# A change to a kernel

A Trainium2 kernel in raw Bass. Each change is traced through the code before it is run; then its result is given, and at the end why.

## The inputs

From the reference program:

~~~python
kernel_name = 'mk_adj_resnorm_d2_adj_r2_6af5ce'
_drawn_inputs = setup_inputs
def setup_inputs(seed: int=0):
    np.random.seed(seed)
    _w = jnp.asarray
    def _rec_inputs():
        import jax
        import jax.numpy as jnp
        _gk = jax.random.key(seed)
        x = -0.000929 + 1 * jax.random.normal(jax.random.fold_in(_gk, 1), (8, 2048, 64), jnp.float32)
        _a = jax.random.bernoulli(jax.random.fold_in(_gk, 2), 0.00390625, (8, 2048, 2048))
        _a = jnp.logical_or(_a, jnp.swapaxes(_a, -1, -2))
        _a = jnp.logical_or(_a, jnp.eye(2048, dtype=bool))
        _af = _a.astype(jnp.float32)
        _af = _af * jax.random.uniform(jax.random.fold_in(_gk, 3), (8, 2048, 2048), jnp.float32, 0.05, 1)
        adj = _af
        return (x, adj)
    x, adj = _rec_inputs()
    def _L0_gnn_setup():
        import jax, jax.numpy as jnp
        import numpy as np
        B, N, C, R = (4, 2048, 64, 16)
        EPS = 1e-12
        key = jax.random.key(seed)
        k_x, k_w, k_u = jax.random.split(key, 3)
        x = jax.random.normal(k_x, (B, N, C), dtype=jnp.float32)
        W = jax.random.uniform(k_w, (B, N, N), dtype=jnp.float32)
        U = 0.01 * jax.random.normal(k_u, (N, R), dtype=jnp.float32)
        w_scale = jnp.asarray(1.0, dtype=jnp.float32)
        return {'x': x, 'W': W, 'U': U, 'w_scale': w_scale}
    _L0_gnn_all = _L0_gnn_setup()
    _L0_gnn_in = {k: v for k, v in _L0_gnn_all.items() if k in ('U', 'w_scale')}
    del _L0_gnn_all
    def _L1_gnn_setup():
        import jax, jax.numpy as jnp
        import numpy as np
        B, N, F_IN, F_OUT = (128, 256, 64, 64)
        key = jax.random.key(seed)
        k1, k2, k3, k4 = jax.random.split(key, 4)
        stdv = 1.0 / np.sqrt(F_OUT)
        inp = jax.random.normal(k1, (B, N, F_IN), dtype=jnp.float32)
        adj = jax.random.uniform(k2, (B, N, N), dtype=jnp.float32)
        weight = jax.random.uniform(k3, (F_IN, F_OUT), minval=-stdv, maxval=stdv, dtype=jnp.float32)
        bias = jax.random.uniform(k4, (F_OUT,), minval=-stdv, maxval=stdv, dtype=jnp.float32)
        return {'input': inp, 'adj': adj, 'weight': weight, 'bias': bias}
    _L1_gnn_all = _L1_gnn_setup()
    _L1_gnn_in = {k: v for k, v in _L1_gnn_all.items() if k in ('weight', 'bias')}
    del _L1_gnn_all
    return {'x': x, 'adj': adj, 'L0_gnn_U': _L0_gnn_in['U'], 'L0_gnn_w_scale': _L0_gnn_in['w_scale'], 'L1_gnn_weight': _L1_gnn_in['weight'], 'L1_gnn_bias': _L1_gnn_in['bias']}
def setup_inputs(seed=0):
    import zlib
    import numpy as np
    out = dict(_drawn_inputs(seed))
    spreads = {}
    factors = {'L0_gnn_U': 64.0}
    for name, (base, spread) in spreads.items():
        noise = np.random.default_rng([zlib.crc32(name.encode()), seed]).standard_normal(out[name].shape)
        drawn = base * np.exp(spread * noise) if base else spread * noise
        out[name] = jnp.asarray(drawn.astype(out[name].dtype))
    for name, factor in factors.items():
        out[name] = (out[name] * factor).astype(out[name].dtype)
    return out
~~~

## The kernel

This version passes the check below.

~~~python
from contextlib import ExitStack
import concourse.bass as bass
from concourse import mybir
F32 = mybir.dt.float32
BF16 = mybir.dt.bfloat16
I32 = mybir.dt.int32
ALU = mybir.AluOpType
ACT = mybir.ActivationFunctionType
AX_X = mybir.AxisListType.X
P = 128
CHUNK = 4
CW = CHUNK * P
DEG_EPS = 1e-12
LN_EPS = 1e-5
LEFT_PARTS = (0, 0, 0, 1, 1, 1, 2, 2)
RIGHT_PARTS = (0, 1, 2, 0, 1, 2, 0, 1)
EARLY = 4
IN_MIX = 2
LEAD = 8
BEHIND = (2, 2, 2, 2, 2, 1, 1, 2, 2, 1, 1, 0)
BY_ONES = 2
FIRST = 4
IN_TURN = 3
SUMS_AHEAD = 7
KT = 8
Z_ORDER = (2, 3, 1, 0)
ROOT_GUESS = 0x5F3759DF
ROOT_ROUNDS = 3
ROOT_STEPS = 2 + 3 * ROOT_ROUNDS
DEG_STEPS = 3 + ROOT_STEPS
N0_STEPS = 8 + ROOT_STEPS
Y_READ = 1
N1_STEPS = 7 + ROOT_STEPS
def build_chunks(T):
    return [(j, g, list(range(CHUNK * g, min(CHUNK * g + CHUNK, j + 1)))) for j in range(T) for g in range(j // CHUNK + 1)]
def diagonal(i):
    return ("diagonal", i, list(range(i + 1, CHUNK * (i // CHUNK) + CHUNK)))
def above(g, i):
    return ("above", i, list(range(CHUNK * g, CHUNK * g + CHUNK)))
def mix_plan():
    def diagonals(i):
        return ("turn", [[diagonal(i), diagonal(i + 2)], [diagonal(i + 1), diagonal(i + 5)],
                         [diagonal(i + 4), diagonal(i + 6)]])
    def turn(*units):
        return ("turn", [[above(g, i)] for g, i in units])
    return [diagonals(0),
            ("rows", 0, [8, 9, 10]),
            ("weight",), turn((1, 0), (1, 1), (1, 2)), ("turn_out",),
            ("rows", 0, [11, 12, 13, 4]),
            turn((1, 3), (2, 0), (3, 0)),
            ("rows", 0, [5, 6, 7, 14]),
            turn((2, 1), (3, 1), (2, 2)),
            ("rows", 0, [0, 1, 2, 3, 15]),
            ("rows", 1, [0]),
            diagonals(8),
            ("turn_y",),
            ("rows", 1, [1]),
            turn((3, 2), (2, 3), (3, 3)),
            ("rows", 1, [12, 2]),
            turn((2, 4), (3, 4), (2, 5)),
            ("rows", 1, [13, 3]),
            turn((3, 5), (2, 6), (3, 6)),
            ("rows", 1, [14, 4]),
            turn((2, 7), (3, 7), (3, 8)),
            ("rows", 1, [5, 6]),
            turn((3, 9), (3, 10), (3, 11)),
            ("rows", 1, [7]), ("piece", 0), ("rows", 1, [8]), ("piece", 1),
            ("build", [0, 1, 2], [0, 1]),
            ("rows", 1, [9, 10]),
            ("build", [3], [2, 3]),
            ("rows", 1, [11, 15])]
def chunk_groups(chunks):
    return [list(range(c, c + 3)) for c in range(FIRST, len(chunks), 3)]
def window_plan(T, chunks):
    n = IN_MIX + LEAD
    groups = chunk_groups(chunks)
    plan = [("piece", IN_MIX), ("turn", 0)] + [("piece", k) for k in range(IN_MIX + 1, n)]
    for group, behind in zip(groups, BEHIND):
        plan += [("chunk", c) for c in group] + [("gate", c) for c in group]
        for _ in range(behind):
            plan.append(("piece", n))
            n += 1
    return plan, n
def graph_layers(nc, x, adj, u, w_scale, weight, bias, out):
    B, N, C = x.shape
    R = u.shape[1]
    T = N // P
    G = T // CHUNK
    chunks = build_chunks(T)
    NCH = len(chunks)
    plan_of_mix = mix_plan()
    entries = [entry for step in plan_of_mix if step[0] == "turn" for entry in step[1]]
    units = [unit for entry in entries for unit in entry]
    fulls = [unit for unit in units if unit[0] == "above"]
    NE, NU, NF = len(entries), len(units), len(fulls)
    done_by = [sum(len(entry) for entry in entries[:e + 1]) for e in range(NE)]
    unit_at = {(unit[1], unit[2][0] // CHUNK): n for n, unit in enumerate(units)}
    tile_at = {(unit[1], unit[2][0] // CHUNK): n for n, unit in enumerate(fulls)}
    PHASES = G // 2
    HALF = T // PHASES
    spread_order = list(range(EARLY, HALF)) + [0] + list(range(HALF, T)) + list(range(1, EARLY))
    next_order = [row for row in spread_order if row >= EARLY]
    pieces = [(m, h) for m in spread_order for h in range(G // 2)]
    NP = len(pieces)
    ONES_FROM = T - BY_ONES
    SUMMED = sum(1 for j, g, _ in chunks if 0 < j < ONES_FROM and CHUNK * g < j)
    first_of_row = {}
    for c, (j, _, _) in enumerate(chunks):
        first_of_row.setdefault(j, c)
    adj_rows = adj.rearrange("b (r p) n -> b r p n", p=P)
    x_tiles = x.rearrange("b (t p) c -> b p t c", p=P)
    out_tiles = out.rearrange("b (t p) c -> b p t c", p=P)
    def place(row, par):
        return row if row >= EARLY or par == 0 else T + row
    def loads(row, b, t, n):
        again = row // HALF + 1
        return 16 * ((1 + again) * (b if row >= EARLY else t) + (1 if n == 1 else 1 + again))
    with ExitStack() as ctx:
        def sb(name, shape, dt=F32):
            return ctx.enter_context(nc.sbuf_tensor(name, shape, dt))
        def pb(name, shape, dt=F32):
            return ctx.enter_context(nc.psum_tensor(name, shape, dt))
        def sem(name):
            return ctx.enter_context(nc.semaphore(name))
        rows = sb("rows", [P, T + EARLY, N])
        xs = sb("xs", [P, 2, T, C])
        shared = sb("shared", [P, N])
        z = shared[:, 0:T * C].rearrange("p (t c) -> p t c", c=C)
        u_left = sb("u_left", [P, N], BF16)
        u_right = sb("u_right", [P, N], BF16)
        kt_more = sb("kt_more", [P, KT - 2, CW])
        kt = [shared[:, T * C:T * C + CW], shared[:, T * C + CW:T * C + 2 * CW]] + [kt_more[:, k, :] for k in range(KT - 2)]
        yt = sb("yt", [P, 2, CW])
        ut = sb("ut", [P, G // 2, CW])
        sums = sb("sums", [P, CW])
        square = sb("square", [P, T, C])
        part = square[:, HALF:2 * HALF]
        ident = sb("ident", [P, P])
        ident_b = sb("ident_b", [P, P], BF16)
        ones = sb("ones", [P, 32])
        weight2 = sb("weight2", [P, P])
        bias_b = sb("bias_b", [P, 1, C])
        scale_b = sb("scale_b", [P, 1])
        row_sums = sb("row_sums", [P, T, G])
        row_sum = sb("row_sum", [P, T])
        deg = sb("deg", [P, T])
        deg_fix = sb("deg_fix", [P, T])
        d = sb("d", [P, T])
        d_out = sb("d_out", [P, T])
        n0_mean = sb("n0_mean", [P, HALF])
        n0_var = sb("n0_var", [P, HALF])
        n0_fix = sb("n0_fix", [P, HALF])
        n0_inv = sb("n0_inv", [P, HALF])
        n1_mean = sb("n1_mean", [P, T])
        n1_var = sb("n1_var", [P, T])
        n1_fix = sb("n1_fix", [P, T])
        n1_inv = sb("n1_inv", [P, T])
        zero = sb("zero", [P, 1])
        warm = sb("warm", [P, 1])
        ps_a = pb("ps_a", [P, 2, CW])
        ps_t = pb("ps_t", [P, 2, CW])
        ps_o = pb("ps_o", [P, 2, CW])
        ps_c = pb("ps_c", [P, CW])
        ps_v = pb("ps_v", [P, CW])
        u_in = rows[:, T + 2, 0:T * R].rearrange("p (t r) -> p t r", r=R)
        u_rest = rows[:, T + 2, 512:512 + T * R].rearrange("p (t r) -> p t r", r=R)
        u_rest2 = rows[:, T + 2, 1024:1024 + T * R].rearrange("p (t r) -> p t r", r=R)
        u_part = rows[:, T + 2, 1536:1536 + 3 * T * R // 2].bitcast(BF16).rearrange("p (s t r) -> p s t r", s=3, r=R)
        u_stack = rows[:, T + 3, :].bitcast(BF16).rearrange("p (e t s r) -> p e t s r", e=2, t=T, r=R)
        adj_in = [sem(f"adj_in{r}") for r in range(T + EARLY)]
        square_in = [sem(f"square_in{g}") for g in range(G)]
        zero_set = sem("zero_set")
        x_in = [sem("x_in0"), sem("x_in1")]
        u_in_done = sem("u_in_done")
        const_in = sem("const_in")
        ident_0 = sem("ident_0")
        ident_1 = sem("ident_1")
        weight_zero = sem("weight_zero")
        const_set = sem("const_set")
        u_split = sem("u_split")
        left_stacked = sem("left_stacked")
        u_turned = sem("u_turned")
        u_ready = sem("u_ready")
        gate_ready = sem("gate_ready")
        gate_done = sem("gate_done")
        flip_ready = sem("flip_ready")
        sum_done = sem("sum_done")
        acc_step = sem("acc_step")
        sums_zero = sem("sums_zero")
        k_done = sem("k_done")
        col_ready = sem("col_ready")
        col_out = sem("col_out")
        col_turned = sem("col_turned")
        deg_step = sem("deg_step")
        z_ready = sem("z_ready")
        scale_done = sem("scale_done")
        kt_ready = sem("kt_ready")
        kt_done = sem("kt_done")
        kt_used = sem("kt_used")
        y_ready = sem("y_ready")
        y_out = sem("y_out")
        y_turned = sem("y_turned")
        n0_step = sem("n0_step")
        x1_ready = sem("x1_ready")
        row_used = sem("row_used")
        u_out = sem("u_out")
        half_spread = sem("half_spread")
        o_ready = sem("o_ready")
        o_out = sem("o_out")
        f_ready = sem("f_ready")
        n1_step = sem("n1_step")
        n1_read = sem("n1_read")
        out_ready = sem("out_ready")
        stored = sem("stored")
        def by_node(a):
            return a.rearrange("q (p t) -> q p t", t=T)
        turn_banks = [ps_t[:, 0, :], ps_t[:, 1, :], ps_c[:, :]]
        def gate_bank(c):
            if c < FIRST:
                return (ps_a[:, 0, :], ps_v[:, :])[c % 2]
            return (ps_a[:, 0, :], ps_a[:, 1, :], ps_v[:, :])[(c - FIRST) % 3]
        def by_tile(ps, half):
            return ps[:, half, :].bitcast(BF16).rearrange("q (t p) -> q p t", t=T // 2)
        block = ctx.enter_context(nc.Block())
        @block.sync
        def _(sp):
            def load_row(b, t, par, row):
                sp.dma_start(rows[:, place(row, par), :], adj_rows[b, row]).then_inc(adj_in[place(row, par)], 16)
            def store(b, par):
                sp.wait_ge(out_ready, b + 1)
                sp.dma_start(out_tiles[b], xs[:, par]).then_inc(stored, 16)
            def behind_the_mix(b, t, par, spread_before=True, last=False):
                if not last:
                    if spread_before:
                        sp.wait_ge(row_used, T * b)
                    else:
                        sp.wait_ge(u_ready, 4)
                    for row in range(EARLY):
                        load_row(b + 1, t + par, 1 - par, row)
                if spread_before:
                    store(b - 1, 1 - par)
                sp.wait_ge(y_ready, PHASES * b + 1)
                for row in range(CHUNK, HALF):
                    load_again(b, par, row, 0, HALF)
                for row in range(CHUNK):
                    load_again(b, par, row, 0, CHUNK)
                for g in (2, 3):
                    sp.wait_ge(kt_ready, NE * b + last_turned(g, HALF))
                    for row in range(CHUNK * g, CHUNK * g + CHUNK):
                        load_again(b, par, row, 0, HALF)
                if not last:
                    load_next(b, t, par, 0)
                sp.wait_ge(y_ready, PHASES * b + PHASES)
                for k, row in enumerate(range(HALF, T, 2)):
                    for near in (row, row + 1):
                        load_again(b, par, near, HALF, CHUNK * (near // CHUNK + 1))
                    if not last and k < IN_TURN:
                        load_next(b, t, par, 1 + k)
            def last_turned(g, before):
                return 1 + max(e for e, entry in enumerate(entries) for _, i, cols in entry
                               if i < before and cols[0] // CHUNK == g)
            def load_again(b, par, row, lo, hi):
                sp.dma_start(rows[:, place(row, par), lo * P:hi * P], adj_rows[b, row][:, lo * P:hi * P]).then_inc(
                    adj_in[place(row, par)], 16)
            def load_next(b, t, par, n):
                row = next_order[n]
                sp.wait_ge(row_used, T * b + spread_order.index(row) + 1)
                load_row(b + 1, t + par, 1 - par, row)
            def behind_the_spread(b, t, par, spread_before=True):
                for n in range(1 + IN_TURN, T - EARLY):
                    load_next(b, t, par, n)
                if spread_before:
                    sp.wait_ge(stored, 16 * b)
                sp.dma_start(xs[:, 1 - par], x_tiles[b + 1]).then_inc(x_in[1 - par], 16)
            sp.dma_start(u_in, u.rearrange("(p t) r -> p t r", p=P)).then_inc(u_in_done, 16)
            for g in range(G):
                for row in range(CHUNK * g):
                    sp.dma_start(rows[:, row, g * CW:(g + 1) * CW],
                                 adj_rows[0, row][:, g * CW:(g + 1) * CW]).then_inc(square_in[g], 16)
                for row in range(CHUNK * g, CHUNK * g + CHUNK):
                    load_again(0, 0, row, 0, CHUNK * (g + 1))
            sp.wait_ge(weight_zero, 1)
            for q in range(2):
                half = slice(C * q, C * q + C)
                sp.dma_start(weight2[half, half], weight).then_inc(const_in, 16)
            sp.dma_start(bias_b[:, 0, :], bias.partition_broadcast(P)).then_inc(const_in, 16)
            sp.dma_start(scale_b[:, :], w_scale.partition_broadcast(P)).then_inc(const_in, 16)
            sp.dma_start(xs[:, 0], x_tiles[0]).then_inc(x_in[0], 16)
            behind_the_mix(0, 0, 0, spread_before=False)
            behind_the_spread(0, 0, 0, spread_before=False)
            for t in range(B // 2 - 1):
                behind_the_mix(2 * t + 1, t, 1)
                behind_the_spread(2 * t + 1, t, 1)
                behind_the_mix(2 * t + 2, t + 1, 0)
                behind_the_spread(2 * t + 2, t + 1, 0)
            behind_the_mix(B - 1, B // 2 - 1, 1, last=True)
            for h in range(G // 2):
                tiles = slice(h * T // 2, (h + 1) * T // 2)
                sp.wait_ge(out_ready, B + h)
                sp.dma_start(out_tiles[B - 1][:, tiles], xs[:, 0, tiles]).then_inc(stored, 16)
            sp.wait_ge(stored, 16 * (B + 1))
        @block.gpsimd
        def _(pool):
            pool.memset(ident[:, :], 0.0).then_inc(ident_0, 1)
            pool.memset(shared[:, :], 0.0).then_inc(sums_zero, 1)
            pool.wait_ge(ident_0, 1)
            pool.affine_select(out=ident[:, :], in_=ident[:, :], compare_op=ALU.not_equal, fill=1.0, base=0,
                               pattern=[[-1, P]], channel_multiplier=1).then_inc(ident_1, 1)
            def column_sums(b, par):
                base = SUMMED * b
                pool.wait_ge(sums_zero, b + 1)
                n = 0
                for c, (j, g, blocks) in enumerate(chunks):
                    w = P * len([i for i in blocks if i < j])
                    if j >= ONES_FROM or not w:
                        continue
                    pool.wait_ge(k_done, NCH * b + c + 1)
                    if n:
                        pool.wait_ge(acc_step, base + n)
                    acc = shared[:, g * CW:g * CW + w]
                    pool.tensor_tensor(acc, acc, rows[:, place(j, par), g * CW:g * CW + w], ALU.add).then_inc(acc_step, 1)
                    n += 1
            column_sums(0, 0)
            column_sums(1, 1)
            for t in range(B // 2 - 1):
                column_sums(2 * t + 2, 0)
                column_sums(2 * t + 3, 1)
        @block.tensor
        def _(pe):
            def build_chunk(b, t, par, c):
                j, g, blocks = chunks[c]
                w = P * len(blocks)
                bank = turn_banks[c % 3]
                if b == 0 and j % CHUNK == 0 and j and g == 0:
                    pe.wait_ge(square_in[j // CHUNK], 16 * j)
                if first_of_row[j] == c:
                    pe.wait_ge(adj_in[place(j, par)], loads(j, b, t, 1))
                if c >= 3:
                    pe.wait_ge(sum_done, NCH * b + c - 2)
                elif b > 0:
                    pe.wait_ge(kt_done, NU * (b - 1) + done_by[NE - 3 + c])
                for k, i in enumerate(blocks):
                    last = pe.transpose(bank[:, k * P:(k + 1) * P],
                                        rows[:, place(i, par), j * P:(j + 1) * P], ident[:, :])
                last.then_inc(flip_ready, 1)
            def gate_chunk(b, c):
                j, g, blocks = chunks[c]
                w = P * len(blocks)
                if c in (2, 3, 4):
                    pe.wait_ge(k_done, NCH * b + c - 1)
                elif c >= 6:
                    pe.wait_ge(k_done, NCH * b + c - 2)
                if b > 0:
                    if c == 0:
                        pe.wait_ge(y_out, PHASES * (b - 1) + 1)
                    elif c == 1:
                        pe.wait_ge(n0_step, N0_STEPS * PHASES * (b - 1) + Y_READ)
                    elif c == 5:
                        pe.wait_ge(y_out, PHASES * b)
                    elif c == 6:
                        pe.wait_ge(n0_step, N0_STEPS * (PHASES * b - 1) + Y_READ)
                pe.matmul(gate_bank(c)[:, 0:w], u_left[:, j * P:(j + 1) * P], u_right[:, g * CW:g * CW + w],
                          start=True, stop=True).then_inc(gate_ready, 1)
            def column_sums(b, par, j):
                if j == ONES_FROM:
                    pe.wait_ge(acc_step, SUMMED * (b + 1))
                    pe.wait_ge(sum_done, NCH * (b + 1))
                    for g in range(G):
                        pe.matmul(ps_c[32 * g:32 * g + 32, :], ones[:, :], shared[:, g * CW:(g + 1) * CW],
                                  start=True, stop=False, skip_group_check=True)
                for g in range(G):
                    w = min(CW, (j - CHUNK * g) * P)
                    pe.wait_ge(k_done, NCH * b + first_of_row[j] + g + 1)
                    last = pe.matmul(ps_c[32 * g:32 * g + 32, 0:w], ones[:, :],
                                     rows[:, place(j, par), g * CW:g * CW + w],
                                     start=False, stop=(j == T - 1), skip_group_check=True)
                if j == T - 1:
                    last.then_inc(col_ready, 1)
            def turn_sums(b):
                pe.wait_ge(col_out, b + 1)
                pe.wait_ge(k_done, NCH * (b + 1))
                if b > 0:
                    pe.wait_ge(n0_step, N0_STEPS * PHASES * b)
                for k in range(CHUNK):
                    last = pe.transpose(ps_v[:, k * P:(k + 1) * P], sums[:, k * P:(k + 1) * P], ident[:, :])
                last.then_inc(col_turned, 1)
            def turn_k(b, par, e):
                if e < 2:
                    pe.wait_ge(k_done, NCH * b + NCH)
                elif e == 2:
                    pe.wait_ge(col_out, b + 1)
                else:
                    pe.wait_ge(kt_done, NU * b + done_by[e - 3])
                lane = 0
                for _, i, cols in entries[e]:
                    for j in cols:
                        last = pe.transpose(turn_banks[e % 3][:, lane * P:(lane + 1) * P],
                                            rows[:, place(j, par), i * P:(i + 1) * P], ident[:, :])
                        lane += 1
                last.then_inc(kt_ready, 1)
            def product(b, par, phase, i, first):
                if phase == 0:
                    pe.wait_ge(z_ready, G * b + Z_ORDER.index(i // CHUNK) + 1)
                for half in range(2):
                    g = 2 * phase + half
                    if (i, g) in unit_at:
                        pe.wait_ge(kt_done, NU * b + unit_at[i, g] + 1)
                    if (i, g) in tile_at:
                        moving = kt[tile_at[i, g] % KT][:, :]
                    else:
                        moving = rows[:, place(i, par), g * CW:(g + 1) * CW]
                    last = pe.matmul(ps_a[C * half:C * half + C, phase, :], z[:, i], moving,
                                     start=first, stop=True, skip_group_check=True)
                    if (i, g) in tile_at:
                        last.then_inc(kt_used, 1)
                return last
            def mix_batch(b, par, spread_before):
                e, began = len(plan_of_mix[0][1]), -1
                for step in plan_of_mix[1:]:
                    if step[0] == "turn":
                        for _ in step[1]:
                            turn_k(b, par, e)
                            e += 1
                    elif step[0] == "rows":
                        phase = step[1]
                        if began >= 0 and phase != began:
                            last.then_inc(y_ready, 1)
                        for i in step[2]:
                            last = product(b, par, phase, i, phase != began)
                            began = phase
                    elif step[0] == "turn_y":
                        turn_y(b, 0)
                    elif step[0] == "piece":
                        piece(b, b // 2, par, step[1])
                    elif step[0] == "build":
                        if b < B - 1:
                            for c in step[1]:
                                build_chunk(b + 1, b // 2 + par, 1 - par, c)
                            for c in step[2]:
                                gate_chunk(b + 1, c)
                    elif spread_before:
                        for h in range(G // 2):
                            (times_weight if step[0] == "weight" else turn_out)(b - 1, h)
                last.then_inc(y_ready, 1)
            def turn_y(b, phase):
                pe.wait_ge(y_out, PHASES * b + phase + 1)
                if phase == 0:
                    pe.wait_ge(scale_done, b + 1)
                else:
                    pe.wait_ge(n0_step, N0_STEPS * (PHASES * b + phase - 1) + Y_READ)
                    if b < B - 1:
                        pe.wait_ge(k_done, NCH * (b + 1) + FIRST)
                for k in range(CHUNK):
                    last = pe.transpose(ps_v[:, k * P:(k + 1) * P], yt[:, phase, k * P:(k + 1) * P], ident[:, :])
                last.then_inc(y_turned, 1)
            def piece(b, t, par, n):
                m, h = pieces[n]
                final = T - 1 if b == B - 1 else spread_order[-1]
                if n == 0 and b > 0:
                    pe.wait_ge(n1_read, 2 * b)
                if h == 0 or b == B - 1:
                    pe.wait_ge(x1_ready, PHASES * b + m // HALF + 1)
                    pe.wait_ge(adj_in[place(m, par)], loads(m, b, t, 2))
                for q in range(2):
                    g = 2 * h + q
                    last = pe.matmul(ps_o[C * q:C * q + C, h, :], xs[:, par, m, :],
                                     rows[:, place(m, par), g * CW:(g + 1) * CW],
                                     start=(m == spread_order[0]), stop=(m == final), skip_group_check=True)
                if b == B - 1 and m == final:
                    last.then_inc(half_spread, 1)
                elif h == G // 2 - 1:
                    last.then_inc(row_used, 1)
            def times_weight(b, h):
                pe.wait_ge(u_out, 2 * b + h + 1)
                pe.wait_ge(const_in, 64)
                pe.matmul(ps_o[:, h, :], weight2[:, :], ut[:, h, :], start=True, stop=True,
                          skip_group_check=True).then_inc(o_ready, 1)
            def turn_out(b, h):
                pe.wait_ge(o_out, 2 * b + h + 1)
                for k in range(CHUNK):
                    last = pe.transpose(ps_o[:, h, k * P:(k + 1) * P], ut[:, h, k * P:(k + 1) * P], ident[:, :])
                last.then_inc(f_ready, 1)
            plan, planned = window_plan(T, chunks)
            def window(b, t, par):
                for what, n in plan:
                    if what == "piece":
                        piece(b, t, par, n)
                    elif what == "turn":
                        turn_y(b, PHASES - 1)
                    elif what == "chunk":
                        build_chunk(b + 1, t + par, 1 - par, n)
                    else:
                        gate_chunk(b + 1, n)
                close_build(b + 1, 1 - par)
                for n in range(planned, NP):
                    piece(b, t, par, n)
            def close_build(b, par):
                for j in range(ONES_FROM, T):
                    column_sums(b, par, j)
                turn_k(b, par, 0)
                turn_k(b, par, 1)
                turn_sums(b)
                turn_k(b, par, 2)
            def turn_stack(e, ps):
                for half in range(2):
                    for tt in range(T // 2):
                        last = pe.transpose(ps[:, half, :].bitcast(BF16)[:, tt * P:(tt + 1) * P],
                                            u_stack[:, e, half * T // 2 + tt].rearrange("p s r -> p (s r)"), ident_b[:, :])
                    last.then_inc(u_turned, 1)
            pe.wait_ge(ident_1, 1)
            for c in range(3):
                build_chunk(0, 0, 0, c)
            pe.wait_ge(const_set, 3)
            pe.wait_ge(left_stacked, 3)
            turn_stack(0, ps_o)
            for c in range(3, 5):
                build_chunk(0, 0, 0, c)
            pe.wait_ge(u_split, 5 + 3)
            turn_stack(1, ps_a)
            for c in range(5, SUMS_AHEAD):
                build_chunk(0, 0, 0, c)
            pe.wait_ge(u_ready, 4)
            for c in range(SUMS_AHEAD):
                gate_chunk(0, c)
            for group in chunk_groups(chunks)[1:]:
                for c in group:
                    build_chunk(0, 0, 0, c)
                for c in group:
                    gate_chunk(0, c)
            close_build(0, 0)
            for b in range(B - 1):
                mix_batch(b, b % 2, b > 0)
                window(b, b // 2, b % 2)
            mix_batch(B - 1, 1, True)
            early = [n for n, (m, _) in enumerate(pieces) if m < HALF and n >= IN_MIX]
            late = [n for n, (m, _) in enumerate(pieces) if m >= HALF]
            order = [[n for n in some if pieces[n][1] == h] for some in (early, late) for h in range(G // 2)]
            for part, some in enumerate(order):
                for k, n in enumerate(some):
                    piece(B - 1, B // 2 - 1, 1, n)
                    if part == 0 and k == 1:
                        turn_y(B - 1, PHASES - 1)
                    if part == 3 and k == 1:
                        times_weight(B - 1, 0)
                    if part == 3 and k == 3:
                        turn_out(B - 1, 0)
            times_weight(B - 1, 1)
            turn_out(B - 1, 1)
        @block.scalar
        def _(act):
            def gate(b, c):
                j, g, blocks = chunks[c]
                w = P * len(blocks)
                act.wait_ge(gate_ready, NCH * b + c + 1)
                act.activation(gate_bank(c)[:, 0:w], gate_bank(c)[:, 0:w], ACT.Sigmoid).then_inc(gate_done, 1)
            def degrees(b):
                act.wait_ge(col_ready, b + 1)
                act.copy(sums[:, :], ps_c[:, :]).then_inc(col_out, 1)
            def spread_out(b):
                act.wait_ge(row_used, T * b + T)
                for h in range(G // 2):
                    act.copy(ut[:, h, :], ps_o[:, h, :]).then_inc(u_out, 1)
            def leave_out(b, h):
                act.wait_ge(o_ready, 2 * b + h + 1)
                act.copy(ut[:, h, :], ps_o[:, h, :]).then_inc(o_out, 1)
            def mix_batch(b, spread_before):
                def turn(e):
                    act.wait_ge(kt_ready, NE * b + e + 1)
                    lane = 0
                    for kind, i, cols in entries[e]:
                        w = len(cols) * P
                        if kind == "above":
                            f = tile_at[i, cols[0] // CHUNK]
                            if f >= KT:
                                act.wait_ge(kt_used, NF * b + f - KT + 1)
                            to = kt[f % KT][:, :]
                        else:
                            to = rows[:, place(i, b % 2), cols[0] * P:(cols[-1] + 1) * P]
                        act.copy(to, turn_banks[e % 3][:, lane:lane + w]).then_inc(kt_done, 1)
                        lane += w
                def leave(phase):
                    act.wait_ge(y_ready, PHASES * b + phase + 1)
                    act.copy(yt[:, phase, :], ps_a[:, phase, :]).then_inc(y_out, 1)
                e, left = 0, 0
                for step in plan_of_mix:
                    if step[0] == "turn":
                        for _ in step[1]:
                            turn(e)
                            e += 1
                    elif step[0] == "weight" and spread_before:
                        for h in range(G // 2):
                            leave_out(b - 1, h)
                    elif step[0] == "build" and b < B - 1:
                        for c in step[2]:
                            gate(b + 1, c)
                    elif step[0] == "rows" and step[1] != left:
                        leave(left)
                        left = step[1]
                leave(left)
            def clear_sums():
                act.copy(shared[:, :], zero[:, :].to_broadcast([P, N])).then_inc(sums_zero, 1)
            def build(b, first):
                if b > 0:
                    clear_sums()
                for c in range(first, NCH):
                    gate(b, c)
                degrees(b)
            act.wait_ge(zero_set, 1)
            act.activation(warm[:, :], zero[:, :], ACT.Sigmoid)
            for part in range(3):
                act.wait_ge(u_split, 2 * part + 1)
                slots = [s for s in range(len(LEFT_PARTS)) if LEFT_PARTS[s] == part]
                act.copy(u_stack[:, 0, :, slots[0]:slots[-1] + 1, :],
                         u_part[:, part].unsqueeze(2).to_broadcast([P, T, len(slots), R])).then_inc(left_stacked, 1)
            for half in range(2):
                act.wait_ge(u_turned, half + 1)
                act.copy(by_node(u_left[:, :])[:, :, half * T // 2:(half + 1) * T // 2], by_tile(ps_o, half)).then_inc(u_ready, 1)
            act.wait_ge(u_turned, 4)
            act.copy(by_node(u_right[:, :])[:, :, T // 2:T], by_tile(ps_a, 1)).then_inc(u_ready, 1)
            act.wait_ge(const_set, 3)
            build(0, 0)
            mix_batch(0, False)
            build(1, FIRST)
            spread_out(0)
            for t in range(B // 2 - 1):
                mix_batch(2 * t + 1, True)
                build(2 * t + 2, FIRST)
                spread_out(2 * t + 1)
                mix_batch(2 * t + 2, True)
                build(2 * t + 3, FIRST)
                spread_out(2 * t + 2)
            mix_batch(B - 1, True)
            for h in range(G // 2):
                act.wait_ge(half_spread, h + 1)
                act.copy(ut[:, h, :], ps_o[:, h, :]).then_inc(u_out, 1)
                leave_out(B - 1, h)
        @block.vector
        def _(dve):
            def inverse_root(link, inv, v, fix):
                bits = inv.bitcast(I32)
                link(dve.tensor_scalar(bits, v.bitcast(I32), 1, None, ALU.logical_shift_right))
                link(dve.tensor_scalar(bits, bits, -1, ROOT_GUESS, ALU.mult, ALU.add))
                for _ in range(ROOT_ROUNDS):
                    link(dve.scalar_tensor_tensor(fix, v, -0.5, inv, ALU.mult, ALU.mult))
                    link(dve.tensor_tensor(fix, fix, inv, ALU.mult))
                    link(dve.scalar_tensor_tensor(inv, fix, 1.5, inv, ALU.add, ALU.mult))
            def add(b, par, c):
                j, g, blocks = chunks[c]
                w = P * len(blocks)
                k = rows[:, place(j, par), g * CW:g * CW + w]
                dve.wait_ge(flip_ready, NCH * b + c + 1)
                dve.tensor_tensor(k, k, turn_banks[c % 3][:, 0:w], ALU.add).then_inc(sum_done, 1)
            def multiply(b, par, c):
                j, g, blocks = chunks[c]
                w = P * len(blocks)
                k = rows[:, place(j, par), g * CW:g * CW + w]
                dve.wait_ge(gate_done, NCH * b + c + 1)
                dve.wait_ge(sum_done, NCH * b + c + 1)
                dve.scalar_tensor_tensor(k, k, 1.0, gate_bank(c)[:, 0:w], ALU.mult, ALU.mult,
                                         accum_out=row_sums[:, j, g:g + 1]).then_inc(k_done, 1)
            def build_first(b, par):
                for some, ready in ([0, 1, 2], [0, 1]), ([3], [2, 3]):
                    for c in some:
                        add(b, par, c)
                    for c in ready:
                        multiply(b, par, c)
            def build(b, par, groups):
                for group in groups:
                    for c in group:
                        add(b, par, c)
                    for c in group:
                        multiply(b, par, c)
            def degrees(b, t, par):
                base = DEG_STEPS * b
                dve.wait_ge(k_done, NCH * b + NCH)
                dve.tensor_reduce(row_sum[:, :], row_sums[:, :, :], AX_X, ALU.add).then_inc(deg_step, 1)
                dve.wait_ge(deg_step, base + 1)
                dve.wait_ge(col_turned, b + 1)
                col = ps_v[:, :].rearrange("p (k g r) -> p g k r", k=CHUNK, r=32)[:, :, :, 0]
                dve.tensor_tensor(deg[:, :].rearrange("p (g k) -> p g k", k=CHUNK),
                                  row_sum[:, :].rearrange("p (g k) -> p g k", k=CHUNK), col, ALU.add).then_inc(deg_step, 1)
                dve.wait_ge(deg_step, base + 2)
                dve.tensor_scalar(deg[:, :], deg[:, :], 0.5, DEG_EPS, ALU.mult, ALU.max).then_inc(deg_step, 1)
                dve.wait_ge(deg_step, base + 3)
                step = [3]
                def link(ins):
                    step[0] += 1
                    ins.then_inc(deg_step, 1)
                    dve.wait_ge(deg_step, base + step[0])
                inverse_root(link, d[:, :], deg[:, :], deg_fix[:, :])
                dve.wait_ge(x_in[par], 16 * t + 16)
                for g in Z_ORDER:
                    s = slice(CHUNK * g, CHUNK * g + CHUNK)
                    dve.tensor_tensor(z[:, s, :], xs[:, par, s, :],
                                      d[:, s].unsqueeze(2).to_broadcast([P, CHUNK, C]), ALU.mult).then_inc(z_ready, 1)
                dve.wait_ge(const_in, 64)
                dve.tensor_scalar(d_out[:, :], d[:, :], scale_b[:, 0:1], 0.5, ALU.mult, ALU.mult).then_inc(scale_done, 1)
                dve.wait_ge(scale_done, b + 1)
            def norm0(b, par, phase):
                base = N0_STEPS * (PHASES * b + phase)
                step = [0]
                def link(ins):
                    step[0] += 1
                    ins.then_inc(n0_step, 1)
                    dve.wait_ge(n0_step, base + step[0])
                s = slice(HALF * phase, HALF * phase + HALF)
                xv = xs[:, par, s, :]
                by_half = xv.rearrange("p (h k) c -> p h k c", h=2)
                y = ps_v[:, :].rearrange("p (k h c) -> p h k c", k=CHUNK, h=2)
                dv = d_out[:, s].rearrange("p (h k) -> p h k", h=2).unsqueeze(3).to_broadcast([P, 2, CHUNK, C])
                sq = square[:, 0:HALF]
                dve.wait_ge(y_turned, PHASES * b + phase + 1)
                link(dve.tensor_tensor(part.rearrange("p (h k) c -> p h k c", h=2), y, dv, ALU.mult))
                link(dve.tensor_tensor(xv, xv, part, ALU.add))
                link(dve.tensor_reduce(n0_mean[:, :], xv, AX_X, ALU.add))
                link(dve.tensor_scalar(n0_mean[:, :], n0_mean[:, :], 1.0 / C, None, ALU.mult))
                link(dve.tensor_tensor(xv, xv, n0_mean[:, :].unsqueeze(2).to_broadcast([P, HALF, C]), ALU.subtract))
                link(dve.tensor_tensor(sq, xv, xv, ALU.mult))
                link(dve.tensor_reduce(n0_var[:, :], sq, AX_X, ALU.add))
                link(dve.tensor_scalar(n0_var[:, :], n0_var[:, :], 1.0 / C, LN_EPS, ALU.mult, ALU.add))
                inverse_root(link, n0_inv[:, :], n0_var[:, :], n0_fix[:, :])
                dve.tensor_tensor(xv, xv, n0_inv[:, :].unsqueeze(2).to_broadcast([P, HALF, C]),
                                  ALU.mult).then_inc(x1_ready, 1)
                dve.wait_ge(x1_ready, PHASES * b + phase + 1)
            def norm1_first(b, par, h, to):
                dve.wait_ge(f_ready, 2 * b + h + 1)
                x1, s = [xs[:, v, h * T // 2:(h + 1) * T // 2, :].rearrange("p (q k) c -> p k q c", k=CHUNK)
                         for v in (par, to)]
                f = ps_o[:, h, :].rearrange("p (k q c) -> p k q c", k=CHUNK, c=C)
                dve.tensor_tensor(s, x1, f, ALU.add).then_inc(n1_read, 1)
                dve.wait_ge(n1_read, 2 * b + h + 1)
            def norm1(run, par, tiles):
                step = [0]
                size = tiles.stop - tiles.start
                def link(ins):
                    step[0] += 1
                    ins.then_inc(n1_step, 1)
                    dve.wait_ge(n1_step, N1_STEPS * run + step[0])
                xv = xs[:, par, tiles]
                mean, var, sq = n1_mean[:, tiles], n1_var[:, tiles], square[:, tiles]
                link(dve.tensor_tensor(xv, xv, bias_b[:, :, :].to_broadcast([P, size, C]), ALU.add))
                link(dve.tensor_reduce(mean, xv, AX_X, ALU.add))
                link(dve.tensor_scalar(mean, mean, 1.0 / C, None, ALU.mult))
                link(dve.tensor_tensor(xv, xv, mean.unsqueeze(2).to_broadcast([P, size, C]), ALU.subtract))
                link(dve.tensor_tensor(sq, xv, xv, ALU.mult))
                link(dve.tensor_reduce(var, sq, AX_X, ALU.add))
                link(dve.tensor_scalar(var, var, 1.0 / C, LN_EPS, ALU.mult, ALU.add))
                inv = n1_inv[:, tiles]
                inverse_root(link, inv, var, n1_fix[:, tiles])
                dve.tensor_tensor(xv, xv, inv.unsqueeze(2).to_broadcast([P, size, C]),
                                  ALU.mult).then_inc(out_ready, 1)
            def mix_batch(b, par, spread_before):
                if spread_before:
                    for h in range(G // 2):
                        norm1_first(b - 1, 1 - par, h, 1 - par)
                    norm1(b - 1, 1 - par, slice(0, T))
                norm0(b, par, 0)
                if b < B - 1:
                    build_first(b + 1, 1 - par)
                norm0(b, par, 1)
            dve.memset(zero[:, :], 0.0).then_inc(zero_set, 1)
            dve.memset(weight2[:, :], 0.0).then_inc(weight_zero, 1)
            dve.memset(ones[:, :], 1.0).then_inc(const_set, 1)
            dve.memset(row_sums[:, :, :], 0.0).then_inc(const_set, 1)
            dve.wait_ge(ident_1, 1)
            dve.tensor_copy(ident_b[:, :], ident[:, :]).then_inc(const_set, 1)
            dve.wait_ge(const_set, 3)
            split = [0]
            def link(ins):
                split[0] += 1
                ins.then_inc(u_split, 1)
                dve.wait_ge(u_split, split[0])
            dve.wait_ge(u_in_done, 16)
            link(dve.tensor_copy(u_part[:, 0], u_in))
            link(dve.tensor_tensor(u_rest, u_in, u_part[:, 0], ALU.subtract))
            link(dve.tensor_copy(u_part[:, 1], u_rest))
            link(dve.tensor_tensor(u_rest2, u_rest, u_part[:, 1], ALU.subtract))
            link(dve.tensor_copy(u_part[:, 2], u_rest2))
            for lo in range(0, len(RIGHT_PARTS), 3):
                hi = min(lo + 3, len(RIGHT_PARTS))
                link(dve.tensor_copy(u_stack[:, 1, :, lo:hi, :],
                                     u_part[:, 0:hi - lo].rearrange("p s t r -> p t s r")))
            for c in range(5):
                add(0, 0, c)
            dve.wait_ge(u_turned, 3)
            dve.tensor_copy(by_node(u_right[:, :])[:, :, 0:T // 2], by_tile(ps_a, 0)).then_inc(u_ready, 1)
            for c in range(5, SUMS_AHEAD):
                add(0, 0, c)
            for c in range(SUMS_AHEAD):
                multiply(0, 0, c)
            build(0, 0, chunk_groups(chunks)[1:])
            degrees(0, 0, 0)
            mix_batch(0, 0, False)
            build(1, 1, chunk_groups(chunks))
            degrees(1, 0, 1)
            for t in range(B // 2 - 1):
                mix_batch(2 * t + 1, 1, True)
                build(2 * t + 2, 0, chunk_groups(chunks))
                degrees(2 * t + 2, t + 1, 0)
                mix_batch(2 * t + 2, 0, True)
                build(2 * t + 3, 1, chunk_groups(chunks))
                degrees(2 * t + 3, t + 1, 1)
            mix_batch(B - 1, 1, True)
            dve.wait_ge(stored, 16 * (B - 1))
            for h in range(G // 2):
                tiles = slice(h * T // 2, (h + 1) * T // 2)
                norm1_first(B - 1, 1, h, 0)
                norm1(B - 1 + h, 0, tiles)
_INS = ["x", "adj", "L0_gnn_U", "L0_gnn_w_scale", "L1_gnn_weight", "L1_gnn_bias"]
def kernel(**inputs):
    import numpy as _np
    import concourse.bacc as _bacc
    from concourse import mybir as _mybir
    from concourse.bass_utils import run_bass_kernel_spmd as _run
    nc = _bacc.Bacc("TRN2", target_bir_lowering=False, num_devices=1, dynamic_dma_scratch_size=2048)
    arrays, args = {}, []
    for name in _INS:
        a = _np.ascontiguousarray(inputs[name])
        if a.ndim == 0:
            a = a.reshape(1)
        arrays[f"in_{name}"] = a
        args.append(nc.dram_tensor(f"in_{name}", a.shape, _mybir.dt.from_np(a.dtype), kind="ExternalInput").ap())
    out = nc.dram_tensor("out", inputs["x"].shape, F32, kind="ExternalOutput").ap()
    graph_layers(nc, *args, out)
    r = _run(nc, [arrays], core_ids=[0])
    return r.results[0]["out"]
~~~

## The check

Each version is built for the chip and then run in the instruction-level simulator with its race detector on. The run must end, and the outputs must be finite and agree with the reference within bounds. A version can fail by a data race, a semaphore race, a deadlock, NaN or inf, wrong values, a read of memory that it has not written, or a refusal by the build. The simulator fills memory that was never written with NaN and refuses most reads of bytes that still belong to an earlier tile. The race detector takes semaphore waits and drains, with what follows from them, as order. Queue order serves between TensorE's matmuls and transposes, except in the row-tile case below; on another engine it does not order a compute instruction's write after an earlier compute instruction's read, whatever the distance. It also counts as data races, when nothing orders them, two engines on one PSUM bank and 32-partition quadrant, reads included; two matmuls from different row tiles of one tiling mode into one bank and quadrant; and two Pool instructions in which different Q7 cores both read or both write the same 16 partitions, the cores being counted from each operand's start partition. A wait on an engine's compute instruction covers its earlier compute instructions. Most reads of SBUF or PSUM bytes last written under another tensor's name are refused, padding included.

## Change 1, to the kernel above

~~~diff
--- before.py
+++ after.py
@@ -22,6 +22,7 @@
 FIRST = 4
 IN_TURN = 3
 SUMS_AHEAD = 7
+ON_TENSOR = (10, 13, 16, 19, 22, 25, 26, 28, 29, 34, 37, 38)
 KT = 8
 Z_ORDER = (2, 3, 1, 0)
 ROOT_GUESS = 0x5F3759DF
@@ -104,6 +105,9 @@
     NP = len(pieces)
     ONES_FROM = T - BY_ONES
     SUMMED = sum(1 for j, g, _ in chunks if 0 < j < ONES_FROM and CHUNK * g < j)
+    BY_HAND = NCH - len(ON_TENSOR)
+    def sums_by(b, c):
+        return sum(1 for k in range(c + 1) if k not in ON_TENSOR) if b == 0 else BY_HAND + NCH * (b - 1) + c + 1
     first_of_row = {}
     for c, (j, _, _) in enumerate(chunks):
         first_of_row.setdefault(j, c)
@@ -335,13 +339,19 @@
                     pe.wait_ge(square_in[j // CHUNK], 16 * j)
                 if first_of_row[j] == c:
                     pe.wait_ge(adj_in[place(j, par)], loads(j, b, t, 1))
-                if c >= 3:
-                    pe.wait_ge(sum_done, NCH * b + c - 2)
+                summed = b == 0 and c in ON_TENSOR
+                if b == 0 and c - 3 in ON_TENSOR:
+                    pe.wait_ge(k_done, c - 2)
+                elif c >= 3:
+                    pe.wait_ge(sum_done, sums_by(b, c - 3))
                 elif b > 0:
                     pe.wait_ge(kt_done, NU * (b - 1) + done_by[NE - 3 + c])
                 for k, i in enumerate(blocks):
                     last = pe.transpose(bank[:, k * P:(k + 1) * P],
                                         rows[:, place(i, par), j * P:(j + 1) * P], ident[:, :])
+                if summed:
+                    last = pe.matmul(bank[:, 0:w], ident[:, :], rows[:, place(j, par), g * CW:g * CW + w],
+                                     start=False, stop=True, skip_group_check=True)
                 last.then_inc(flip_ready, 1)
             def gate_chunk(b, c):
                 j, g, blocks = chunks[c]
@@ -364,7 +374,7 @@
             def column_sums(b, par, j):
                 if j == ONES_FROM:
                     pe.wait_ge(acc_step, SUMMED * (b + 1))
-                    pe.wait_ge(sum_done, NCH * (b + 1))
+                    pe.wait_ge(sum_done, sums_by(b, NCH - 1))
                     for g in range(G):
                         pe.matmul(ps_c[32 * g:32 * g + 32, :], ones[:, :], shared[:, g * CW:(g + 1) * CW],
                                   start=True, stop=False, skip_group_check=True)
@@ -645,6 +655,8 @@
                     link(dve.tensor_tensor(fix, fix, inv, ALU.mult))
                     link(dve.scalar_tensor_tensor(inv, fix, 1.5, inv, ALU.add, ALU.mult))
             def add(b, par, c):
+                if b == 0 and c in ON_TENSOR:
+                    return
                 j, g, blocks = chunks[c]
                 w = P * len(blocks)
                 k = rows[:, place(j, par), g * CW:g * CW + w]
@@ -655,8 +667,13 @@
                 w = P * len(blocks)
                 k = rows[:, place(j, par), g * CW:g * CW + w]
                 dve.wait_ge(gate_done, NCH * b + c + 1)
-                dve.wait_ge(sum_done, NCH * b + c + 1)
-                dve.scalar_tensor_tensor(k, k, 1.0, gate_bank(c)[:, 0:w], ALU.mult, ALU.mult,
+                left = k
+                if b == 0 and c in ON_TENSOR:
+                    left = turn_banks[c % 3][:, 0:w]
+                    dve.wait_ge(flip_ready, c + 1)
+                else:
+                    dve.wait_ge(sum_done, sums_by(b, c))
+                dve.scalar_tensor_tensor(k, left, 1.0, gate_bank(c)[:, 0:w], ALU.mult, ALU.mult,
                                          accum_out=row_sums[:, j, g:g + 1]).then_inc(k_done, 1)
             def build_first(b, par):
                 for some, ready in ([0, 1, 2], [0, 1]), ([3], [2, 3]):
~~~

### Trace

1. The diff, hunk by hunk.
- `ON_TENSOR` names twelve chunks, and `BY_HAND` and `sums_by` recount `sum_done`.
- `build_chunk` changes its reuse wait on `turn_banks`. For a named chunk of batch 0 it adds a matmul `ident` × `rows` into the bank with `start=False`.
- `column_sums` on the tensor queue changes its `sum_done` target before writing `ps_c`.
- `add` returns early for a named chunk.
- `multiply` reads `turn_banks[c % 3]` as its first operand instead of `rows`, waiting on `flip_ready`.

2. Chunk numbering. T=16, G=4.
- j=0..3 give c=0..3. j=4..7 give c=4..11, two each. j=8..11 give c=12..23, three each. j=12..15 give c=24..39, four each. NCH=40.
- The named chunks are c=10 (j=7, g=0), 13, 16, 19, 22 (j=8..11, g=1), 25, 26 (j=12, g=1 and 2), 28, 29 (j=13, g=0 and 1), 34 (j=14, g=2), and 37, 38 (j=15, g=1 and 2).
- Each lies wholly below the diagonal group, so each has four blocks and w=512, which is one full PSUM bank.

3. Are the `sum_done` counts consistent?
- BY_HAND = 40 − 12 = 28. For b=0, `sums_by(0, 9)` = 10, `sums_by(0, 11)` = 11 and `sums_by(0, 39)` = 28.
- For b=1, `sums_by(1, 0)` = 28 + 0 + 1 = 29, the 29th increment. For b=2, c=0 it is 28 + 40 + 1 = 69.
- Adds run in ascending c on the Vector queue, so each value names one add. The counts agree.

4. Does the reuse wait in `build_chunk` cover the last reader of the bank?
- For c=13, c−3=10 is named, so `pe.wait_ge(k_done, c - 2)` waits for 11, which is `multiply` of chunk 10, the reader of bank 1.
- For c=14, c−3=11 gives `sum_done` ≥ 11, the add of chunk 11.
- For c=29, c−3=26 waits for `k_done` 27. For c=37, c−3=34 waits for 35.
- Later batches take the `elif` branches, with `kt_done` as before. Within the chunk builds, the bank's readers are covered.

5. Can those waits lock?
- Groups are [4,5,6], [7,8,9], [10,11,12], and so on up to [37,38,39].
- When the tensor queue reaches build 13 it has already issued gates 10, 11 and 12. The Vector queue adds 11 and 12, then multiplies 10, which needs `flip_ready` 11 and `gate_done` 11. Both come from work already issued.
- The last group is the same shape: build 37 needs `k_done` 35 from the preceding group [34,35,36]. No cycle appears.

6. Operands of the new `multiply`.
- `left = turn_banks[c % 3][:, 0:w]` is PSUM, and the other tensor input, `gate_bank(c)[:, 0:w]`, is PSUM too.
- The Trainium skill's PSUM page says a VectorE instruction may take at most one tensor input from PSUM. Given two, the chip reads the second as zeros and reports no error.
- The gate would then count as zero for twelve chunks, if the simulator models it. Whether the builder refuses is not shown by any printed line. This is a fault of legality or of values.

7. Does the accumulating matmul meet the right written-bits?
- Four transposes of 128 columns go into one bank. Then `pe.matmul(bank[:, 0:w], ident[:, :], ..., start=False, ...)` covers all 512 columns.
- The same page says a `first_mm` write clears the bits of the whole 2 KiB bank on the quadrants it touches. If each transpose carries that flag, the fourth clears the bits of columns 0–383 and leaves only 384–511 set.
- The matmul would then overwrite columns 0–383 with the plain row and drop the transposed half. The flag that `pe.transpose` uses by default is not in the printed lines. Under the usual start flag, three quarters of each named chunk is wrong.

8. Does the in-place write of `rows` hold up?
- The new matmul reads `rows[place(j)]` after `adj_in` has been waited for at the first chunk of row j, and before `flip_ready`.
- `multiply` writes the same bytes only after `dve.wait_ge(flip_ready, c + 1)`. That line orders read before write.
- Transposes of other chunks read rows i<j at column block j, above the diagonal, which this write does not touch.

9. Who else takes the three turn banks once the build ends?
- `turn_k` with e=0 and e=1 uses `ps_t` and waits for `k_done` 40. For e=2 it uses `ps_c` after `col_out`. These are ordered.
- `column_sums` for j=14 writes `ps_c`, which is `turn_banks[2]`. Chunk 38 has 38 % 3 = 2, so its flip sits in `ps_c` and its reader is now `multiply(0, 0, 38)`.

10. What orders that multiply before the ones matmuls at j=14?
- The waits are `pe.wait_ge(acc_step, SUMMED * (b + 1))` and `pe.wait_ge(sum_done, sums_by(b, NCH - 1))`, with value 28.
- The 28th `sum_done` is the add of chunk 39. On the Vector queue the last group runs add 39 (37 and 38 return early), then multiply 37, 38, 39. So 28 is reached before multiply 38 starts.
- `acc_step`: Pool skips j ≥ 14, so its largest `k_done` wait is for a chunk of j=13, at most c=31.
- The tensor queue's last `k_done` wait before this is in `gate_chunk(0, 39)`, for 39 − 2 = 37, covering multiply 36 only.
- The four `start=True` matmuls into `ps_c[32 * g:32 * g + 32, :]` come next. The row loop's `k_done` wait (33 at g=0) follows them.

11. Consequence for batch 0.
- The tensor engine writes all four quadrants of `ps_c` while multiply 38 reads the same bytes, with no semaphore path from `k_done` 39 to those writes. Before the change the bank's reader was add 38, covered by `sum_done` 40.
- Multiply 38 also waits for gate 38 and for multiply 37, so it comes late, and the overwrite is likely in time as well as unordered. It is a write against a read and a bank conflict, on every schedule.
- From b=1 on, the adds again read `ps_c`, and 68 covers add 39 of batch 1.

12. Weighing.
- The `ps_c` race is closed by no line and is established from printed waits alone.
- The two-PSUM operand could be met earlier, if a build check exists; the skill describes it as silent.
- The written-bits fault and the zero-read would show only when outputs are compared, after the race detector has spoken.
- The forecast is a data race on `ps_c` between multiply 38 and the ones matmuls, with a build refusal as the main alternative.

Verdict before the run: it fails with a data race (chance of passing: 3 in 100).

### Result

The version was refused by the build.

~~~text
AssertionError: scalar_tensor_tensor: in0 and in1 cannot both be in PSUM; an instruction reads at most one non-scalar input from PSUM (copy one to SBUF first)
  line 647, in graph_layers: @block.vector
  line 808, in _: build(0, 0, chunk_groups(chunks)[1:])
  line 689, in build: multiply(b, par, c)
  line 676, in multiply: dve.scalar_tensor_tensor(k, left, 1.0, gate_bank(c)[:, 0:w], ALU.mult, ALU.mult,
~~~

## Trying a fix

Step 6 found this: the message's in0 is `left`, a `turn_banks` slice, and in1 is `gate_bank(c)[:, 0:w]`, both PSUM, at lines 676 and 689. The gate moves to idle `kt_more`; the written-bits and `ps_c` faults of steps 7 and 10 are mended too.

~~~diff
--- before.py
+++ after.py
@@ -224,4 +224,8 @@
                 return (ps_a[:, 0, :], ps_v[:, :])[c % 2]
             return (ps_a[:, 0, :], ps_a[:, 1, :], ps_v[:, :])[(c - FIRST) % 3]
+        def gate_out(b, c):
+            if b == 0 and c in ON_TENSOR:
+                return kt_more[:, ON_TENSOR.index(c) % (KT - 2), :]
+            return gate_bank(c)
         def by_tile(ps, half):
             return ps[:, half, :].bitcast(BF16).rearrange("q (t p) -> q p t", t=T // 2)
@@ -347,10 +351,14 @@
                 elif b > 0:
                     pe.wait_ge(kt_done, NU * (b - 1) + done_by[NE - 3 + c])
+                if summed:
+                    pe.matmul(bank[:, 0:w], ident[:, :], rows[:, place(j, par), g * CW:g * CW + w],
+                              start=True, stop=True, skip_group_check=True)
                 for k, i in enumerate(blocks):
-                    last = pe.transpose(bank[:, k * P:(k + 1) * P],
-                                        rows[:, place(i, par), j * P:(j + 1) * P], ident[:, :])
-                if summed:
-                    last = pe.matmul(bank[:, 0:w], ident[:, :], rows[:, place(j, par), g * CW:g * CW + w],
-                                     start=False, stop=True, skip_group_check=True)
+                    to = bank[:, k * P:(k + 1) * P]
+                    block_in = rows[:, place(i, par), j * P:(j + 1) * P]
+                    if summed:
+                        last = pe.matmul(to, block_in, ident[:, :], start=False, stop=True, skip_group_check=True)
+                    else:
+                        last = pe.transpose(to, block_in, ident[:, :])
                 last.then_inc(flip_ready, 1)
             def gate_chunk(b, c):
@@ -376,4 +384,6 @@
                     pe.wait_ge(acc_step, SUMMED * (b + 1))
                     pe.wait_ge(sum_done, sums_by(b, NCH - 1))
+                    if b == 0:
+                        pe.wait_ge(k_done, ON_TENSOR[-1] + 1)
                     for g in range(G):
                         pe.matmul(ps_c[32 * g:32 * g + 32, :], ones[:, :], shared[:, g * CW:(g + 1) * CW],
@@ -563,5 +573,5 @@
                 w = P * len(blocks)
                 act.wait_ge(gate_ready, NCH * b + c + 1)
-                act.activation(gate_bank(c)[:, 0:w], gate_bank(c)[:, 0:w], ACT.Sigmoid).then_inc(gate_done, 1)
+                act.activation(gate_out(b, c)[:, 0:w], gate_bank(c)[:, 0:w], ACT.Sigmoid).then_inc(gate_done, 1)
             def degrees(b):
                 act.wait_ge(col_ready, b + 1)
@@ -674,5 +684,5 @@
                 else:
                     dve.wait_ge(sum_done, sums_by(b, c))
-                dve.scalar_tensor_tensor(k, left, 1.0, gate_bank(c)[:, 0:w], ALU.mult, ALU.mult,
+                dve.scalar_tensor_tensor(k, left, 1.0, gate_out(b, c)[:, 0:w], ALU.mult, ALU.mult,
                                          accum_out=row_sums[:, j, g:g + 1]).then_inc(k_done, 1)
             def build_first(b, par):
~~~

Each multiply now reads one PSUM tensor. Six `kt_more` slots cost no space; a gate reusing one follows the old multiply through `gate_ready`, and the mix copies follow `k_done` 40. A full-width starting matmul precedes four accumulating identity matmuls, so no bits are cleared between. `k_done` 39 orders `ps_c` after multiply 38, without a cycle. The remaining risk is the simulator's rule for accumulation over sub-ranges or fp32 matmul rounding; a pass is likely. Chance of passing: 88 in 100.

The patched version passed the check.

The pass confirms that one PSUM operand for each `multiply` satisfies the build and that the patched program agrees with the reference; it was not run on a chip. The patch cures the fault and keeps all twelve chunks. The added `k_done` wait delays the batch 0 ones matmuls until multiply 38. "the written-bits and `ps_c` faults" overstates the first: the flag of `pe.transpose` is not printed. Neither hunk was tested alone.

## Why change 1 failed

The rule that decides the case comes from the message: an instruction reads at most one non-scalar input from PSUM. The Trainium skill's PSUM page states the same limit for VectorE. Before the change the first tensor input was `k`, a slice of `rows` in SBUF, so only the gate came from PSUM.

On a chip. The build refuses this version, so no program exists and nothing reaches a chip.

The trace in hindsight. Step 6 found both PSUM operands and the rule, then left open whether the builder refuses. Step 12 ranked the `ps_c` race above it with "could be met earlier, if a build check exists". It assumed without checking that an illegal operand would get as far as a run. The check lists a refusal by the build among the failures, and each version is built before the race detector runs, so a build check on the pair, once it exists, is met before any race. The message shows that it exists.

Steps 10 and 11 recount correctly: `sum_done` 28 comes before multiply 38, and the last earlier `k_done` wait is 37, covering multiply 36. The failing version's race was not run. In the patched version the `k_done` wait for 39 closes that path.

Step 8 leaves out the diagonal blocks: a chunk that holds block i = j also reads row j at column block j. The write of a named chunk lies wholly below the diagonal and does not touch those either, so its conclusion stands.

Step 7 rested on a "usual start flag" that is not printed. The patched version does not settle it, because its named chunks use no `pe.transpose`: one full-width matmul starts the bank, and four matmuls add to it.

To carry over. When a change moves one input of a VectorE two-tensor instruction into PSUM, check at once where the other tensor input lives. Two in PSUM are refused at build, ahead of any race that the same change opens.
